# A change to a kernel

A Trainium2 kernel in Tile. Each change is traced through the code before it is run; then its result is given, and at the end why.

## The inputs

From the reference program:

~~~python
kernel_name = 'mk_gnn_preln_d4_gnn_r8_0e4945'
~~~

The reference program's inputs, by name, type and shape:

~~~text
x: float32 [12500, 128]
src: int32 [200000]
dst: int32 [200000]
edge_attr_3: float32 [200000, 3]
edge_attr_64: float32 [200000, 64]
edge_weight1: float32 [200000, 1]
L0_gnn_W: float32 [128, 128]
L0_gnn_att_src: float32 [128]
L0_gnn_att_dst: float32 [128]
L0_gnn_bias: float32 [128]
L0_gnn_We: float32 [64, 128]
L0_gnn_be: float32 [128]
L1_gnn_Wq: float32 [128, 128]
L1_gnn_bq: float32 [128]
L1_gnn_Wk: float32 [128, 128]
L1_gnn_bk: float32 [128]
L1_gnn_Wv: float32 [128, 128]
L1_gnn_bv: float32 [128]
L1_gnn_We1: float32 [128, 1]
L1_gnn_be1: float32 [128]
L1_gnn_We2: float32 [8, 128]
L1_gnn_be2: float32 [8]
L1_gnn_Wo: float32 [128, 128]
L1_gnn_bo: float32 [128]
L1_gnn_ln_g: float32 [128]
L1_gnn_ln_b: float32 [128]
L2_gnn_W: float32 [128, 128]
L2_gnn_b: float32 [128]
L3_gnn_W_self: float32 [128, 128]
L3_gnn_W_neigh: float32 [128, 128]
L3_gnn_b: float32 [128]
L3_gnn_gamma: float32 [128]
L3_gnn_beta: float32 [128]
~~~

## The kernel

This version passes the check below. Parts that the changes do not touch are left out, as marked.

~~~python
import math
from contextlib import ExitStack
import numpy as np
import concourse.bacc as bacc
import concourse.bass as bass
import concourse.tile as tile
from concourse import mybir
from concourse._compat import with_exitstack
from concourse.bass_utils import run_bass_kernel_spmd
F32 = mybir.dt.float32
I32 = mybir.dt.int32
BF16 = mybir.dt.bfloat16
F16 = mybir.dt.float16
AF = mybir.ActivationFunctionType
OP = mybir.AluOpType
AX = mybir.AxisListType
PE = mybir.EngineType.PE
DVE = mybir.EngineType.DVE
ACT = mybir.EngineType.Activation
SP = mybir.EngineType.SP
PSUM = bass.MemoryType.PSUM
DRAM = bass.MemoryType.DRAM
P = 128
D = 128
N = 12500
NB = (N + P - 1) // P
NP = NB * P
NFULL = N // P
NREST = N - NFULL * P
E = 200000
R = 1600
RC = -(-R // P)
H = 8
HD = D // H
ED = D + H + 1
PARTS = 2
PART = STORED = F16
SCALE = 4096.0
G = 4
W = 2 * G
NT = -(-((E + NB * (P - 1)) // P) // W) * W
NG = NT // G
IC = -(-NT // P)
NW = -(-E // (G * P))
TB = 16
NS = NB * TB
OV = 56
NV = (NS + OV) // W
SV = NS // W
ROW = D + 5
FEW = 16
SPLIT = 36 * P
CLASSES = 2 * FEW
COLS = (SPLIT // FEW, (NP - SPLIT) // FEW)
LATE = 155
BELOW = 2
BUCKETS = NB * CLASSES
BC = -(-BUCKETS // P)
AT_ONCE = 4
ZB = 7
KEY_BITS = 0x30000000
NOWHERE = NP
GROUPS = [(b, min(b + 4, NB)) for b in range(0, NB, 4)]
# ... lines 64 to 70 stand in the diff
    return [(b, min(b + 4, hi)) for b in range(lo, hi, 4)]
def chunk_sign(c, level):
    if level < 17:
        return 1 if c == RC - 1 or (c >> (level - 15)) & 1 else -1
    if level == 17:
        return 1 if c == RC - 1 or 4 <= c < 8 else -1
    return 1 if c >= 8 else -1
IN_RANGE = "the chip computes it as a count over the first 97 blocks"
class Net:
    def __init__(self, tc, a, out):
        self.tc, self.nc, self.a, self.out = tc, tc.nc, a, out
        self.banks = 1
    def rows(self, v, n, parts=P):
        return bass.AP(tensor=v.tensor, offset=v.offset, ap=[[0, parts], [1, n]])
    def column(self, v, n):
        return bass.AP(tensor=v.tensor, offset=v.offset, ap=[[1, n], [1, 1]])
    def transposed(self, psum, out, in_, n):
        m = in_.shape[1]
        p = self.bank(psum)[:, :P]
        self.nc.tensor.transpose(p[:m, :n], in_, self.ident[:n, :n])
        self.nc.vector.tensor_copy(out, p[:m, :n])
    def bank(self, psum):
        return psum.tile([P, 512 * self.banks], F32, name="bank", bufs=2)
    def constants(self, pool, temp, psum):
        nc, a = self.nc, self.a
        ij = pool.tile([P, P], I32, name="ij")
        nc.gpsimd.iota(ij, pattern=[[1, P]], base=0, channel_multiplier=-1)
        self.ident = pool.tile([P, P], F32, name="ident")
        nc.vector.tensor_scalar(self.ident, ij, 0.0, None, op0=OP.is_equal)
        self.iota = pool.tile([P, P], F32, name="iota")
        nc.gpsimd.iota(self.iota, pattern=[[1, P]], base=0, channel_multiplier=0,
                       allow_small_or_imprecise_dtypes=True)
        self.lane = pool.tile([P, 1], F32, name="lane")
        nc.gpsimd.iota(self.lane, pattern=[[0, 1]], base=0, channel_multiplier=1,
                       allow_small_or_imprecise_dtypes=True)
        self.ones = pool.tile([P, P], F32, name="ones")
        nc.vector.memset(self.ones, 1.0)
        self.iotab = pool.tile([P, P], BF16, name="iotab")
        nc.vector.tensor_copy(self.iotab, self.iota)
        self.eps = pool.tile([P, 1], F32, name="eps")
        nc.vector.memset(self.eps, 1e-5)
        self.w0 = pool.tile([P, D + 2], F32, name="w0")
        nc.sync.dma_start(self.w0[:, :D], a["L0_gnn_W"])
        att = temp.tile([P, 2], F32, name="att")
        nc.sync.dma_start(att[:, 0:1], self.column(a["L0_gnn_att_src"], D))
        nc.sync.dma_start(att[:, 1:2], self.column(a["L0_gnn_att_dst"], D))
        w0t = temp.tile([P, P], F32, name="w0t")
        self.transposed(psum, w0t, self.w0[:, :D], D)
        p = self.bank(psum)
        nc.tensor.matmul(p[:, :2], w0t, att, start=True, stop=True)
        nc.vector.tensor_copy(self.w0[:, D:], p[:, :2])
        self.bias0 = pool.tile([P, D], F32, name="bias0")
        nc.sync.dma_start(self.bias0, self.rows(a["L0_gnn_bias"], D))
    def later_constants(self, pool, temp, psum):
        nc, a = self.nc, self.a
        def row(name, key, n=D):
            t = pool.tile([P, n], F32, name=name)
            nc.sync.dma_start(t, self.rows(a[key], n))
            return t
        def col(name, key):
            t = pool.tile([P, 1], F32, name=name)
            nc.sync.dma_start(t, self.column(a[key], D))
            return t
        def weight(name, key, out=None, flip=True):
            shape = a[key].shape
            raw = temp.tile([P, D], F32, name="raw", bufs=2)
            nc.sync.dma_start(raw[:shape[0], :shape[1]], a[key])
# ... lines 138 to 260 left out
    def sort_constants(self, pool):
# ... lines 262 to 280 left out
        for c in range(RC):
            sign = float(np.prod([chunk_sign(c, level) for level in range(15, 19)]))
# ... lines 283 to 298 left out
    def store_rows(self, flat, t):
        nc = self.nc
        whole = (RC - 1) * P
        nc.sync.dma_start(bass.AP(tensor=flat.tensor, offset=flat.offset, ap=[[P, P], [P * P, RC - 1], [1, P]]),
                          t[:, :RC - 1, :])
        nc.sync.dma_start(bass.AP(tensor=flat.tensor, offset=flat.offset + whole * P,
                                  ap=[[P, R - whole], [1, P]]), t[:R - whole, RC - 1, :])
    def load_rows(self, t, flat):
        nc = self.nc
        whole = (RC - 1) * P
        nc.sync.dma_start(t[:, :RC - 1, :],
                          bass.AP(tensor=flat.tensor, offset=flat.offset, ap=[[P, P], [P * P, RC - 1], [1, P]]))
        nc.sync.dma_start(t[:R - whole, RC - 1, :],
                          bass.AP(tensor=flat.tensor, offset=flat.offset + whole * P, ap=[[P, R - whole], [1, P]]))
# ... lines 313 to 323 left out
    def pack_buckets(self, key, own, other, more):
# ... lines 325 to 330 left out
        nc.vector.tensor_scalar(more, own, float(COLS[0]), float(FEW), op0=OP.is_ge, op1=OP.mult)
# ... lines 332 to 339 left out
    def unpack_buckets(self, own, other, more, key):
# ... lines 341 to 347 left out
        nc.vector.scalar_tensor_tensor(other, other, float(FEW), more, op0=OP.mult, op1=OP.add)
        nc.vector.tensor_scalar(more, more, float(FEW), float(SPLIT - FEW), op0=OP.is_ge, op1=OP.mult)
        nc.vector.tensor_tensor(other, other, more, op=OP.add)
    def sort(self, work, psum, keys, aux=None):
        nc = self.nc
        at, ax = 0, 0
        def flat(t):
            return t.rearrange("p c e -> p (c e)")
        def exchange(pieces, rest=(), both=True):
            nonlocal at
            k, o = flat(keys[at]), flat(keys[1 - at])
            if aux:
                mask, first = self.bank(psum), self.bank(psum)
                swap = work.tile([P, RC * P // 2], F32, name="swap")
                v = flat(aux[ax])
# ... lines 363 to 395 left out
        def turn(dst, src, level):
            for c0 in range(0, RC, 4):
# ... lines 398 to 400 left out
                for j in range(n):
                    c = c0 + j
                    cols = flat(src)[:, c * P:c * P + rows]
# ... lines 404 to 414 left out
                else:
                    nc.scalar.activation(flat(dst)[:, c0 * P:c0 * P + rows], p[:, 0, :rows], AF.Copy)
# ... lines 417 to 463 left out
    def items(self, pool, keep, psum, name, own, first):
# ... lines 465 to 483 left out
        nc.vector.tensor_scalar(low, self.lane, float(P), None, op0=OP.mult)
# ... lines 485 to 487 left out
        nc.vector.scalar_tensor_tensor(row[:NB, :], row[:NB, :], float(P), inside[:NB, :], op0=OP.mult, op1=OP.add)
# ... lines 489 to 493 left out
        nc.vector.memset(start[:, NB:], float(E))
# ... lines 495 to 523 left out
        tiles = keep.tile([1, NT], I32, name=f"tiles{name}")
        pw = psum.tile([P, IC, 2], F32, name="pw")
        for c0 in range(0, NT, 512):
            m = min(512, NT - c0)
# ... lines 528 to 530 left out
            nc.vector.tensor_scalar(ti[:nb, :], ti[:nb, :], cols[:nb, 0:1], None, op0=OP.is_ge)
# ... lines 532 to 537 left out
        nc.vector.tensor_scalar(blk, pw[:, :, 0], float(P), None, op0=OP.mult)
# ... lines 539 to 541 left out
        nc.vector.tensor_scalar(at, at, add[:, 0:1], float(R - 1), op0=OP.add, op1=OP.min)
# ... lines 543 to 545 left out
    def fill(self, pool, psum, name, pairs, own, other, idx, place, extra=None, lanes=None):
        nc = self.nc
        _, blk, rows = pairs
        for c in range(IC):
            m = min(P, NT - c * P)
# ... lines 551 to 577 left out
    def one_hot(self, pool, place, bufs=3):
# ... lines 579 to 582 left out
    def turned(self, psum, pool, hot, bufs=2):
# ... lines 584 to 590 left out
    def add_to_blocks(self, psum, acc, hot, values, blocks, n, bufs=4):
# ... lines 592 to 618 left out
    def count_of(self, pool, on, n):
        t = pool.tile([1, 1], I32, name="count")
        self.nc.vector.tensor_scalar(t, on[0:1, :], float(n), None, op0=OP.mult)
# ... lines 622 to 646 left out
    def bucket_starts(self, work, take, keys, firsts, shifted, lanes, places, over):
# ... lines 648 to 687 left out
        nc.vector.scalar_tensor_tensor(row, row, float(P), inside, op0=OP.mult, op1=OP.add)
# ... lines 689 to 739 left out
    def buckets(self, work, psum, table, lanes, place, finish, classes=CLASSES, zb=ZB):
# ... lines 741 to 800 left out
    def sum_again(self, work, psum, acc, table, bins, over):
        nc = self.nc
        idx, place, tiles = bins
        count = self.count_of(work, over, NT)
# ... lines 805 to 824 left out
    def windows(self, pool, psum, dram, lists, own, other, rel, ownf, otherf, size, count, lanes):
# ... lines 826 to 839 left out
        nc.vector.tensor_scalar(base, p[:, :RC], float(NP - P - 1), None, op0=OP.min)
        based = dram.tile([1, RC * P], F32, name=f"based{size}")
        nc.sync.dma_start(bass.AP(tensor=based.tensor, offset=based.offset, ap=[[1, P], [P, RC], [1, 1]]),
                          base[:, :, None])
        line = pool.tile([1, count], F32, name="line")
        nc.sync.dma_start(line, bass.AP(tensor=based.tensor, offset=based.offset, ap=[[count * size, 1], [size, count]]))
# ... lines 846 to 848 left out
        for i, e in enumerate((P - 1, (E - 1) % P)):
            nc.vector.tensor_sub(far[:, i, :], ownf[:, :, e], base)
            nc.vector.tensor_scalar(valid[:, i, :], ownf[:, :, e], float(NOWHERE), None, op0=OP.is_lt)
        nc.vector.tensor_scalar(far, far, float(P), None, op0=OP.is_ge)
        nc.vector.tensor_mul(far, far, valid)
        some = pool.tile([P, 2 + len(PREP)], F32, name="somefar")
        nc.vector.tensor_reduce(some[:, 0:1], far.rearrange("p a c -> p (a c)"), axis=AX.X, op=OP.add)
        last = (NW - LATE) * G - 1
        nc.vector.scalar_tensor_tensor(some[:, 1:2], ownf[:, last // P, P - 1:], float(SPLIT),
                                       self.ident[:, last % P:last % P + 1], op0=OP.is_ge, op1=OP.mult)
        for i, (_, hi) in enumerate(PREP):
            row = min(2 * after_step(hi), NW) * G
            if hi == NB or row >= NW * G:
                nc.vector.memset(some[:, 2 + i:3 + i], 0.0)
            else:
                nc.vector.scalar_tensor_tensor(some[:, 2 + i:3 + i], ownf[:, row // P, 0:1], float(hi * P),
                                               self.ident[:, row % P:row % P + 1], op0=OP.is_lt, op1=OP.mult)
        p = self.bank(psum)
        nc.tensor.matmul(p[:, :2 + len(PREP)], self.ones, some, start=True, stop=True)
        nc.vector.tensor_scalar(self.found[size], p[:, 0:2], 0.5, None, op0=OP.is_gt)
        nc.vector.tensor_reduce(self.soon, p[:, 2:2 + len(PREP)], axis=AX.X, op=OP.max)
# ... lines 870 to 875 left out
        nc.vector.tensor_scalar(none, ownf[:, RC - 1, :], float(NOWHERE), -1000.0, op0=OP.is_ge, op1=OP.mult)
# ... lines 877 to 906 left out
    def source_tiles(self, pool, psum, bufs, short, oblocks, obases, keys, shifted, values, firsts, lanes, lengths):
        nc = self.nc
        flat = [t.rearrange("p c e -> p (c e)") for t in bufs]
        idx, place, length = flat[0].bitcast(I32), flat[3], flat[1]
# ... lines 911 to 913 left out
        f, below = flat[0][:, :R], flat[1].bitcast(BF16)[:, :R]
# ... lines 915 to 928 left out
        nc.vector.tensor_scalar(on, self.lane, float(NB), None, op0=OP.is_lt)
# ... lines 930 to 938 left out
        nc.vector.tensor_scalar(plus, part[:, 2:3], float(P), None, op0=OP.mult)
        nc.vector.tensor_scalar(later, self.lane, float(2 * TB), None, op0=OP.is_ge)
        nc.vector.tensor_scalar(more, self.lane, -2.0 * TB, float(P), op0=OP.add, op1=OP.mult)
# ... lines 942 to 958 left out
        nc.vector.scalar_tensor_tensor(start, count, float(P), inside, op0=OP.mult, op1=OP.add)
# ... lines 960 to 962 left out
        nc.vector.tensor_scalar(over, over, -float(TB * P - P + 1), 0.0, op0=OP.add, op1=OP.max)
# ... lines 964 to 975 left out
        nc.vector.tensor_scalar(take, self.iota, ends[:, 0:1], None, op0=OP.is_ge)
        nc.vector.tensor_scalar(past, self.iota, ends[:, 1:2], None, op0=OP.is_ge)
# ... lines 978 to 984 left out
        nc.vector.tensor_scalar(past[:, 0:1], ends[:, 0:1], -float(P), float(3 * TB * P), op0=OP.mult, op1=OP.add)
# ... lines 986 to 996 left out
        nc.vector.tensor_scalar(blk, p[:, RC:], -1.0, float(P), op0=OP.add, op1=OP.mult)
# ... lines 998 to 1018 left out
        for t, flat in ((short, lanes), (far, lengths)):
            nc.sync.dma_start(flat.rearrange("(c p) e -> p c e", p=P), t)
# ... lines 1021 to 1032 left out
    def source_pairs(self, pool, key, sown, sother):
        nc = self.nc
        first = pool.tile([P, RC], F32, name="firstp")
        with self.tc.tile_pool(name="unpack", bufs=1) as work:
# ... lines 1037 to 1042 left out
            nc.vector.memset(first, float(NOWHERE))
# ... lines 1044 to 1047 left out
    def pair_lists(self, pool, psum, name, own, other, first, *more):
        idx = pool.tile([P, NT], I32, name=f"idx{name}")
        place = pool.tile([P, NT], F32, name=f"place{name}")
# ... lines 1051 to 1055 left out
    def layer0_table(self, dram, pool, work, psum, acc, x):
# ... lines 1057 to 1066 left out
        for c0, c1 in CHUNKS:
            k = c1 - c0
            self.layernorm_stats(work, ln, c0, c1, x[:, c0:c1, :])
            for lo, hi in groups(c0, c1):
# ... lines 1071 to 1076 left out
            at = slice(c0, c1)
# ... lines 1078 to 1083 left out
            for b in range(c0, c1, 7):
# ... lines 1085 to 1091 left out
            nc.scalar.dma_start(tb_view[:, at, :], tb[:, at, :])
            nc.vector.tensor_max(own, own, acc[:, at, D + 3])
            nc.vector.tensor_mul(acc[:, at, :D + 1], acc[:, at, :D + 1], own[:, :, None].to_broadcast([P, k, D + 1]))
            nc.vector.memset(acc[:, at, D + 1:ROW], 0.0)
            yield None
        ends = work.tile([P, 4], F32, name="ends")
        both = asd.rearrange("p b c -> p c b")
        nc.vector.tensor_reduce(ends[:, 0:2], both, axis=AX.X, op=OP.max)
        nc.vector.tensor_reduce(ends[:, 2:4], both, axis=AX.X, op=OP.min)
        nc.vector.tensor_scalar(ends[:, 2:4], ends[:, 2:4], -1.0, None, op0=OP.mult)
        most = self.spread_max(work, psum, ends)
        least = pool.tile([P, 1], F32, name="least")
        nc.vector.tensor_scalar(least, most[:, 2:3], -1.0, None, op0=OP.mult)
        far = work.tile([P, 2], F32, name="far")
        nc.vector.tensor_max(far, most[:, 0:2], most[:, 2:4])
        wide = pool.tile([P, 1], F32, name="wide")
        nc.vector.tensor_add(wide, far[:, 0:1], far[:, 1:2])
        nc.vector.tensor_scalar(wide, wide, 60.0, None, op0=OP.is_gt)
        yield asd, least, wide
    def layer0_edges(self, work, psum, acc, lists, background, prep):
        nc = self.nc
        idx, place, mask, blocks, bases = lists
        n = D + 2
        self.banks = 2
        steps = background(psum)
        pts = psum.tile([P, 4, W, 3], F32, name="pt", bufs=1)
        for s in range(-(-NW // 2)):
            lo, two = s * W, min(2, NW - 2 * s)
            m = two * G
            rows = work.tile([P, W, ROW], F32, name="rows", bufs=5)
            for j in range(m):
                self.gather(rows[:, j, :], self.hw, idx, lo + j)
            lane = work.tile([P, W * P], BF16, name="lanes", bufs=3)
            nc.sync.dma_start(lane[:, :m * P], self.rows(self.dlanes[lo:lo + m, :], m * P))
            near = work.tile([P, 2, 3], BF16, name="near", bufs=4)
            for i, v in enumerate(self.blocks_of(bases, 2 * s, two, [SP], NP - P - 1)):
                nc.sync.dma_start(near[:, i, :], self.tb[bass.ds(v, P), :])
            b = self.blocks_of(blocks, 2 * s, two, [DVE], NB - 2)
            mine = work.tile([P, W, P], BF16, name="mine", bufs=2)
            nc.vector.tensor_scalar(mine.rearrange("p g e -> p (g e)")[:, :m * P], lane[:, :m * P], self.lane, None,
                                    op0=OP.is_equal)
            pt = pts[:, s % 4]
            for j in range(m):
                nc.tensor.matmul(pt[:, j, :], mine[:, j, :], near[:, j // G, :], start=True, stop=True)
            w = work.tile([P, W], F32, name="weight", bufs=3)
            nc.vector.tensor_reduce(w[:, :m], pt[:, :m, :], axis=AX.X, op=OP.add)
            nc.vector.tensor_mul(w[:, :m], w[:, :m], rows[:, :m, D + 2])
            nc.vector.tensor_max(w[:, :m], w[:, :m], rows[:, :m, D + 3])
            minus = work.tile([P, W], F32, name="minus", bufs=3)
            nc.vector.tensor_scalar(minus[:, :m], w[:, :m], -1.0, None, op0=OP.mult)
            nc.vector.reciprocal(rows[:, :m, D + 1], w[:, :m])
            hot = work.tile([P, W, P], F32, name="weights", bufs=2)
            for j in range(m):
                at = place[:, lo + j:lo + j + 1]
                if j % G < 3:
                    off = work.tile([P, P], BF16, name="off", bufs=8)
                    nc.scalar.activation(off, self.iotab, AF.Abs, bias=at, scale=-1.0)
                    nc.scalar.activation(hot[:, j, :], off, AF.Relu, bias=w[:, j:j + 1], scale=minus[:, j:j + 1])
                else:
                    nc.vector.tensor_scalar(hot[:, j, :], self.iota, at, w[:, j:j + 1], op0=OP.is_equal, op1=OP.mult)
            p = psum.tile([P, 2, n], F32, name="psum", bufs=2)
            for i in range(two):
                for j in range(i * G, i * G + G):
                    nc.tensor.matmul(p[:, i, :], hot[:, j, :], rows[:, j, :n], start=j % G == 0, stop=j % G == G - 1)
                d = acc[:, bass.ds(b[i], 2), :n]
                for h in range(2):
# ... lines 1158 to 1164 stand in the diff
            pass
        self.banks = 1
    def layer0_wide(self, pool, acc, asd, least, wide, edges):
        nc, tc = self.nc, self.tc
        m, n = ROW, D + 1
        nc.vector.tensor_max(wide, wide, self.sparse)
        once = self.count_of(pool, wide, 1)
        with tc.tile_pool(name="l01", bufs=1) as work, tc.tile_pool(name="ps01", bufs=1, space=PSUM) as psum, \
                tc.For_i(0, once, 1):
            dbins = self.pair_lists(work, psum, "d", *edges)
            tiles = dbins[2]
            top = work.tile([P, NB], F32, name="top")
            nc.vector.tensor_scalar(top, asd[:, :, 0], least, None, op0=OP.subtract)
            with tc.For_i(0, NT, G) as lo:
                i, q = self.tiles_at(work, dbins, lo)
                rows = work.tile([P, G, m], F32, name="rows")
                for j in range(G):
                    self.gather(rows[:, j, :], self.hw, i, j)
                over = work.tile([P, G], F32, name="over")
                nc.vector.tensor_scalar(over, rows[:, :, D + 4], least, None, op0=OP.subtract)
                spread = work.tile([P, G, P], F32, name="spread")
                p = psum.tile([P, G, P], F32, name="pspread")
                for j in range(G):
                    nc.vector.tensor_scalar(spread[:, j, :], self.iota, q[:, j:j + 1],
                                            over[:, j:j + 1], op0=OP.is_equal, op1=OP.mult)
                    nc.tensor.transpose(p[:, j, :], spread[:, j, :], self.ident)
                peak = work.tile([P, G], F32, name="peak")
                nc.vector.tensor_reduce(peak, p, axis=AX.X, op=OP.max)
                blocks = self.blocks_of(tiles, lo, G, [DVE])
                for j in range(G):
                    d = top[:, bass.ds(blocks[j], 1)]
                    nc.vector.tensor_max(d, d, peak[:, j:j + 1])
            at = work.tile([P, NB, 2], F32, name="at")
            nc.vector.tensor_copy(at[:, :, 0], asd[:, :, 1])
            nc.vector.tensor_scalar(top, top, least, None, op0=OP.add)
            nc.vector.tensor_add(top, top, asd[:, :, 1])
            nc.vector.scalar_tensor_tensor(at[:, :, 1], top, 0.2, top, op0=OP.mult, op1=OP.max)
            own = work.tile([P, NB], F32, name="ownv")
            nc.vector.tensor_add(own, asd[:, :, 0], asd[:, :, 1])
            nc.vector.scalar_tensor_tensor(own, own, 0.2, own, op0=OP.mult, op1=OP.max)
            nc.vector.tensor_sub(own, own, at[:, :, 1])
            nc.scalar.activation(own, own, AF.Exp)
            nc.sync.dma_start(acc[:, :, :m], self.hw.rearrange("(b p) d -> p b d", p=P))
            nc.vector.tensor_mul(acc[:, :, :n], acc[:, :, :n], own[:, :, None].to_broadcast([P, NB, n]))
            nc.vector.memset(acc[:, :, n:m], 0.0)
            v = work.tile([P, G, n + 1], F32, name="weighted")
            nc.vector.memset(v[:, :, n:], 1.0)
            with tc.For_i(0, NT, G) as lo:
                i, q = self.tiles_at(work, dbins, lo)
                rows = work.tile([P, G, m], F32, name="rows")
                for j in range(G):
                    self.gather(rows[:, j, :], self.hw, i, j)
                blocks = self.blocks_of(tiles, lo, G, [DVE, PE])
                hot = self.one_hot(work, q, bufs=1)
                mine = self.turned(psum, work, hot, bufs=1)
                p = psum.tile([P, G, 2], F32, name="pat")
                for j in range(G):
                    nc.tensor.matmul(p[:, j, :], mine[:, j, :],
                                     at[:, bass.ds(blocks[j], 1), :].rearrange("p a c -> p (a c)"),
                                     start=True, stop=True)
                z = work.tile([P, G], F32, name="z")
                nc.vector.tensor_add(z, p[:, :, 0], rows[:, :, D + 4])
                nc.vector.scalar_tensor_tensor(z, z, 0.2, z, op0=OP.mult, op1=OP.max)
                nc.vector.tensor_sub(z, z, p[:, :, 1])
                nc.vector.tensor_scalar_min(z, z, 61.0)
                w = work.tile([P, G], F32, name="w")
                nc.scalar.activation(w, z, AF.Exp)
                for j in range(G):
                    nc.scalar.activation(v[:, j, :n], rows[:, j, :n], AF.Copy, scale=w[:, j:j + 1])
                self.add_to_blocks(psum, acc, hot, v, blocks, n + 1, bufs=1)
    def layer1_tables(self, work, psum, acc, ln, views):
        nc = self.nc
# ... lines 1237 to 1256 stand in the diff
                for j in range(n):
                    h = work.tile([P, D], F32, name="h", bufs=2)
                    nc.scalar.activation(h, x[:, lo + j, :], AF.Relu, bias=ln[1][:, c0 + lo + j:c0 + lo + j + 1],
                                         scale=ln[0][:, c0 + lo + j:c0 + lo + j + 1])
# ... lines 1261 to 1267 stand in the diff
                    p = bank()[:, :3 * D]
                    nc.tensor.matmul(p, self.onesb, self.parts, start=True, stop=False)
                    nc.tensor.matmul(p, ht[:, j, :], self.qkv, start=False, stop=True)
                    nc.scalar.activation(q[:, j, 0, :], p[:, :D], AF.Copy)
# ... lines 1272 to 1278 stand in the diff
    def cutoff(self, cut, turns, length):
        nc = self.nc
        nc.vector.tensor_scalar(turns, length, 0.1, None, op0=OP.mult)
        nc.vector.tensor_copy(cut, turns)
        nc.vector.scalar_tensor_tensor(cut, cut, -10.0, length, op0=OP.mult, op1=OP.add)
        nc.scalar.activation(cut, cut, AF.Sin, scale=math.pi / 10.0)
        nc.vector.tensor_mul(cut, cut, cut)
        nc.vector.tensor_scalar(cut, cut, -1.0, 1.0, op0=OP.mult, op1=OP.add)
        nc.vector.scalar_tensor_tensor(cut, length, 5.0, cut, op0=OP.is_lt, op1=OP.mult)
    def attention(self, work, psum, kvt, qd, acc, weighted, lists, length, cut, every):
        nc = self.nc
        idx, place, void, oblocks, obases = lists
        lengths, lanes = self.by_tile
        state = [{} for _ in range(NV)]
        wide = [P, W, H]
        pbs = psum.tile([P, 2, W, 2, H], F32, name="pb")
        def at(g):
            return slice(g * W, g * W + W)
        def spread(t, g):
            return bass.AP(tensor=t.tensor, offset=t.offset + g * W * P, ap=[[0, P], [1, W * P]])
        def load(g):
            s = state[g]
            s["near"] = work.tile([P, W * P], F32, name="near", bufs=3)
            nc.sync.dma_start(s["near"], spread(lengths, g))
            s["lanes"] = work.tile([P, W * P], F16, name="lanes", bufs=4)
            nc.sync.dma_start(s["lanes"], spread(lanes, g))
        def query(g):
            s = state[g]
            if g >= SV:
                q = work.tile([P, W, 2 * D], F16, name="queries", bufs=2)
                for j, base in enumerate(self.blocks_of(obases, (g - SV) * W, W, [SP], NP - P)):
                    nc.sync.dma_start(q[:, j, :], qd[bass.ds(base, P), :])
                s["query"] = [q[:, j, :] for j in range(W)]
            elif g % 2 == 0:
                q = work.tile([P, 2 * D], F16, name="query", bufs=3)
                b = g * W // TB
                nc.sync.dma_start(q, qd[b * P:b * P + P, :])
                s["query"] = [q] * W
            else:
                s["query"] = state[g - 1]["query"]
        def take(g):
            s = state[g]
            s["rows"] = [work.tile([P, G, 2 * D], F32, name="rows", bufs=10) for _ in range(W // G)]
            for j in range(W):
                self.gather(s["rows"][j // G][:, j % G, :], kvt, idx, g * W + j)
        def near(g):
            t = state[g]["near"]
            nc.scalar.activation(t, t, AF.Tanh, bias=self.be1, scale=self.we1)
        def mine(g):
            s = state[g]
            s["mine"] = []
            for i in range(W // G):
                t = work.tile([P, G, P], F16, name="mine", bufs=4)
                nc.vector.tensor_scalar(t.rearrange("p g e -> p (g e)"), s["lanes"][:, i * G * P:(i + 1) * G * P],
                                        self.lane, None, op0=OP.is_equal)
                s["mine"].append(t)
        def hot(g, i):
            s = state[g]
            t = work.tile([P, G, P], F32, name=f"hot{i}", bufs=2)
            p = place[:, g * W + i * G:g * W + (i + 1) * G]
            if i == 0:
                off = work.tile([P, G, P], BF16, name="off", bufs=2)
                for j in range(G):
                    nc.scalar.activation(off[:, j, :], self.iotab, AF.Abs, bias=p[:, j:j + 1], scale=-1.0)
                nc.scalar.activation(t, off, AF.Relu, bias=self.ones[:, 0:1], scale=-1.0)
            else:
                nc.vector.tensor_tensor(t, self.iotap[:, None, :].to_broadcast([P, G, P]),
# ... lines 1346 to 1363 left out
        def logits(g):
# ... lines 1365 to 1376 left out
            nc.vector.tensor_mul(lg, lg, cut[:, c, None].to_broadcast(wide))
# ... lines 1378 to 1426 left out
    def attend(self, work, psum, kvt, q, acc, v, idx, place, length, cut, void, near, lanes, tiles, lo, top=None,
# ... lines 1428 to 1462 left out
        nc.vector.tensor_mul(lg, lg, cut[:, :, None].to_broadcast([P, G, H]))
# ... lines 1464 to 1482 left out
    def layer1_edges(self, pool, kvt, qd, acc, lists, length, cut, slength, pairs, background):
# ... lines 1484 to 1488 left out
        nc.vector.memset(every, -1e30)
        with tc.tile_pool(name="l1a", bufs=1) as work, tc.tile_pool(name="ps11", bufs=1, space=PSUM) as psum:
# ... lines 1491 to 1493 left out
            with tc.manual_schedule():
                steps = background(work, lambda: both[:, 1, :])
                for i, _ in enumerate(self.attention(work, psum, kvt, qd, acc, weighted, lists, length, cut, every)):
# ... lines 1497 to 1509 left out
        nc.vector.tensor_scalar(near, near, -60.0, None, op0=OP.is_ge)
# ... lines 1511 to 1515 left out
        count = self.count_of(pool, far, NT)
        shift = pool.tile([P, H], F32, name="shift")
        with tc.For_i(0, once, 1), ExitStack() as stack:
            nc.vector.memset(acc, 0.0)
            nc.vector.memset(every, -1e30)
            tlengths, tlanes = self.by_tile
            with tc.tile_pool(name="l1p", bufs=1) as lists1, tc.tile_pool(name="ps14", bufs=1, space=PSUM) as psum:
                tlength = lists1.tile([P, NT], F32, name="tlength")
                idx, place, tiles = self.pair_lists(lists1, psum, "s", *self.source_pairs(lists1, *pairs), (slength, tlength, tlengths), tlanes)
                tcut = lists1.tile([P, NT], F32, name="tcut")
                tvoid = lists1.tile([P, NT], F32, name="tvoid")
                nc.vector.tensor_scalar(tcut, place, -1.0, float(P - 1), op0=OP.mult, op1=OP.add)
                nc.vector.tensor_max(tcut, tcut, place)
                nc.vector.tensor_scalar(tvoid, tcut, float(P - 1), -1e30, op0=OP.is_gt, op1=OP.mult)
                self.cutoff(tcut, lists1.tile([P, NT], I32, name="turns"), tlength)
# ... lines 1531 to 1535 left out
            def again(work, psum, lo, **more):
# ... lines 1537 to 1539 left out
                p, n, c, u = (work.tile([P, G], F32, name=f"{name}a") for name in ("place", "length", "cut", "void"))
# ... lines 1541 to 1548 left out
            with tc.tile_pool(name="ps13", bufs=1, space=PSUM) as psum:
                with tc.For_i(0, NT, G) as lo:
# ... lines 1551 to 1554 left out
            with tc.tile_pool(name="ps13", bufs=1, space=PSUM) as psum:
                with tc.For_i(0, NT, G) as lo:
# ... lines 1557 to 1563 left out
    def layer1_out(self, x, ln, acc, eps):
        nc, tc = self.nc, self.tc
        with tc.tile_pool(name="l1c", bufs=2) as work, tc.tile_pool(name="ps13", bufs=2, space=PSUM) as psum:
            nc.vector.tensor_copy(self.outdeg, acc[:, :, D + H])
            rden = work.tile([P, NB, H], F32, name="rden", bufs=1)
            ln2 = self.layernorm(work, "inner")
            for c0, c1 in CHUNKS:
                nc.vector.tensor_add(rden[:, c0:c1, :], acc[:, c0:c1, D:D + H],
                                     eps[:, None, :].to_broadcast([P, c1 - c0, H]))
                nc.vector.reciprocal(rden[:, c0:c1, :], rden[:, c0:c1, :])
                inner = work.tile([P, CHUNK, D], F32, name="inner")
                for lo, hi in groups(c0, c1):
# ... lines 1576 to 1579 left out
                    nc.vector.tensor_mul(o[:, :k].rearrange("p g (h d) -> p g h d", h=H),
                                         acc[:, lo:hi, :D].rearrange("p g (h d) -> p g h d", h=H),
                                         rden[:, lo:hi, :, None].to_broadcast([P, k, H, HD]))
# ... lines 1583 to 1594 left out
                self.layernorm_stats(work, ln2, c0, c1, inner)
                for lo, hi in groups(c0, c1):
# ... lines 1597 to 1602 left out
                yield c0, c1
# ... lines 1604 to 1608 left out
        taken, groups_in, per = 0, NV * W // G, TB // G
# ... lines 1610 to 1643 left out
    def layer2_table(self, dram, pool, x, acc, chunks):
# ... lines 1645 to 1647 left out
        with tc.tile_pool(name="l20", bufs=1) as work:
            ln, scaled = self.layernorm(work), self.layernorm(work, "scaled")
            for c0, c1 in chunks:
# ... lines 1651 to 1655 left out
                self.layernorm_stats(work, ln, c0, c1, x[:, c0:c1, :])
                self.scale(scaled, ln, c0, c1, dinv)
                for lo, hi in groups(c0, c1):
# ... lines 1659 to 1685 left out
    def layer2_out(self, x, acc, y, dinv):
        nc, tc = self.nc, self.tc
        y_view = y.rearrange("(b p) d -> p b d", p=P)
        with tc.tile_pool(name="l2o", bufs=2) as work, tc.tile_pool(name="ps23", bufs=2, space=PSUM) as psum:
            by = work.tile([P, NB], F32, name="by", bufs=1)
            nc.vector.tensor_scalar(by, dinv, 1.0 / SCALE, None, op0=OP.mult)
            for c0, c1 in CHUNKS:
                more = work.tile([P, CHUNK, D], F32, name="more", bufs=3)
                nc.sync.dma_start(more[:, :c1 - c0], y_view[:, c0:c1, :])
                for lo, hi in groups(c0, c1):
# ... lines 1696 to 1709 left out
                yield c0, c1
    def layer3_table(self, dram, keep, x, chunks):
# ... lines 1712 to 1720 left out
        with tc.tile_pool(name="l3t", bufs=1) as pool, tc.tile_pool(name="ps3t", bufs=1, space=PSUM) as psum:
# ... lines 1722 to 1730 left out
            for c0, c1 in chunks:
                self.layernorm_stats(pool, ln, c0, c1, x[:, c0:c1, :])
                self.scale(table_ln, ln, c0, c1)
                for lo, hi in groups(c0, c1):
# ... lines 1735 to 1739 left out
    def late_sums(self, keep, work, psum, table, lists):
# ... lines 1741 to 1747 left out
        nc.vector.tensor_scalar(slot, slot, float(low), float(low), op0=OP.max, op1=OP.subtract)
# ... lines 1749 to 1811 left out
                    p = psum.tile([P, 512], F32, name="py").rearrange("p (b e) -> p b e", e=P)
# ... lines 1813 to 1817 left out
                    p = psum.tile([P, 512], F32, name="py")[:, :k * P].rearrange("p (b e) -> p b e", e=P)
# ... lines 1819 to 1825 left out
                p = psum.tile([P, 512], F32, name="py")[:, :COLS[0]]
# ... lines 1827 to 1851 left out
            mult = pool.tile([P, 1], F32, name="mult")
# ... lines 1853 to 1894 left out
def gnn(ctx: ExitStack, tc: tile.TileContext, a, out):
    nc = tc.nc
    net = Net(tc, a, out)
    dram = ctx.enter_context(tc.tile_pool(name="dram", bufs=1, space=DRAM))
    keep = ctx.enter_context(tc.tile_pool(name="keep", bufs=1))
    net.spare = dram.tile([1, G * P], F32, name="spare")
    net.spare16 = dram.tile([1, G * P], F16, name="spare16")
    net.indeg = keep.tile([P, NB], F32, name="indeg")
    net.outdeg = keep.tile([P, NB], F32, name="outdeg")
# ... lines 1904 to 1908 left out
    bufs = [late.tile([P, RC, P], F32, name=f"list{i}") for i in range(5)]
    flat = [t.rearrange("p c e -> p (c e)") for t in bufs]
# ... lines 1911 to 1917 left out
    net.load_x = load_x
    def rows(name, dtype):
        return dram.tile([R, P], dtype, name=name)
    net.found = {n: keep.tile([P, 2], F32, name=f"found{n}") for n in (G, W)}
    net.sparse = net.found[G][:, 0:1]
    net.early = keep.tile([P, 1], F32, name="early")
    net.soon = keep.tile([P, 1], F32, name="soon")
    with tc.tile_pool(name="x00", bufs=1, side="right") as xpool, tc.tile_pool(name="bin", bufs=1) as pool, \
# ... lines 1926 to 1941 left out
        nc.tensor.matmul(count, net.ones, some, start=True, stop=True)
        nc.vector.tensor_scalar(some, count, 0.5, None, op0=OP.is_gt)
        unsorted = net.count_of(pool, some, 1)
        with tc.tile_pool(name="dsort", bufs=1) as more, tc.For_i(0, unsorted, 1):
            keys = [more.tile([P, RC, P], F32, name=f"keyd{i}") for i in range(2)]
            net.pack(keys[0], own, other)
            *_, (key, _) = net.sort(more, psum, keys)
            net.unpack(own, other, key)
        net.store_rows(down, own)
        net.store_rows(dother, other)
        dfirst = keep.tile([P, RC], F32, name="dfirst")
        nc.vector.memset(dfirst, float(NOWHERE))
        nc.vector.tensor_copy(dfirst[:, :RC - 1], own[:, :RC - 1, 0])
        nc.vector.tensor_copy(dfirst[:R - (RC - 1) * P, RC - 1:], own[:R - (RC - 1) * P, RC - 1, 0:1])
        edges = down, dother, dfirst
        lists = (dlist.tile([P, R], I32, name="idxd"), dlist.tile([P, R], F32, name="placed"),
                 dlist.tile([P, NW, 2], F32, name="mask"), dlist.tile([1, NW], I32, name="firstb"),
                 dlist.tile([1, NW], I32, name="based"))
        net.dlanes = rows("dlanes", BF16)
        with tc.tile_pool(name="l00", bufs=1) as work, tc.tile_pool(name="ps00", bufs=1, space=PSUM) as psum2:
            table = net.layer0_table(dram, dlist, work, psum2, acc, x)
            scores = None
            for _ in net.windows(work, psum, dram, lists, own, other, falls, bufs[3], bufs[4], G, NW,
                                 net.dlanes):
                scores = next(table, None) or scores
            for more in table:
                scores = more or scores
            asd, least, wide = scores
            nc.vector.tensor_max(net.early, net.found[G][:, 0:1], net.found[G][:, 1:2])
    late_lists = [dram.tile(shape, dtype, name=f"late{i}") for i, (shape, dtype) in enumerate(
        (([P, LATE * G], I32), ([P, LATE * G], F32), ([P, LATE, 2], F32), ([1, LATE], I32)))]
    for t, f in zip(late_lists, (lists[0][:, (NW - LATE) * G:NW * G], lists[1][:, (NW - LATE) * G:NW * G],
                                 lists[2][:, NW - LATE:, :], lists[3][:, NW - LATE:])):
        nc.sync.dma_start(t, f)
    dbins = tuple(dram.tile(shape, dtype, name=f"far{i}")
                  for i, (shape, dtype) in enumerate((([P, NT], I32), ([P, NT], F32), ([1, NT], I32))))
    net.sbins = tuple(dram.tile(shape, dtype, name=f"fars{i}")
                      for i, (shape, dtype) in enumerate((([P, NT], I32), ([P, NT], F32), ([1, NT], I32))))
    net.by_place = tuple(dram.tile([P, NT], F32, name=f"byplace{i}") for i in range(3))
    sown, sother, slength = rows("sown", I32), rows("sother", I32), rows("slength", F32)
    skeys, firsts = dram.tile([R + 1, P], I32, name="skeys"), dram.tile([1, R], F32, name="firsts_")
    shifted, shiftedl = (bass.AP(tensor=t.tensor, offset=t.offset, ap=[[1, n * P], [1, 1]])
                         for t, n in ((skeys, R + 1), (slength, R)))
    net.by_tile = dram.tile([NT, P], F32, name="lengths"), dram.tile([NT, P], F16, name="slanest")
    oblocks, obases = (late.tile([1, OV], I32, name=name) for name in ("oblocks", "obases"))
    sort_pool = sort_open.enter_context(tc.tile_pool(name="ssort", bufs=1, side="right"))
    keys, aux = bufs[:2], bufs[2:4]
    short = sort_pool.tile([P, RC, P], F16, name="shortt")
    def background(psum):
        own, other = keys[1].bitcast(I32), aux[1].bitcast(I32)
        net.load_edges(own, a["src"], NOWHERE)
        net.load_edges(other, a["dst"], 0)
        net.pack_buckets(keys[0], own, other, aux[0].bitcast(I32))
        net.load_edges(aux[0], a["edge_weight1"], 0.0)
        yield from net.later_constants(keep, sort_pool, psum)
        for r in net.sort(sort_pool, psum, keys, aux):
            if r:
                key, length = r
            yield
        net.store_rows(skeys, key.bitcast(I32))
        net.store_rows(slength, length)
        nc.sync.dma_start(skeys[R:R + 1, :], key[R - (RC - 1) * P - 1:R - (RC - 1) * P, RC - 1, :].bitcast(I32))
        whole = (RC - 1) * P
        nc.sync.dma_start(bass.AP(tensor=firsts.tensor, offset=firsts.offset, ap=[[1, P], [P, RC - 1], [1, 1]]),
                          key[:, :RC - 1, 0:1])
        nc.sync.dma_start(bass.AP(tensor=firsts.tensor, offset=firsts.offset + whole, ap=[[1, R - whole], [1, 1]]),
                          key[:R - whole, RC - 1, 0:1])
# ... lines 2009 to 2014 stand in the diff
    views = tuple(t.rearrange("(b p) d -> p b d", p=P) for t in (kvt, qd, xd))
    xd_view = views[2]
    ln = net.layernorm(late)
    with tc.tile_pool(name="l02", bufs=1) as work, tc.tile_pool(name="ps02", bufs=2, space=PSUM) as psum:
        tables = net.layer1_tables(work, psum, acc, ln, views)
# ... lines 2020 to 2026 stand in the diff
            pass
    sort_open.close()
    net.layer0_wide(dlist, acc, asd, least, wide, edges)
    nc.vector.tensor_copy(net.indeg, acc[:, :, D + 1])
    nc.vector.tensor_max(wide, wide, net.soon)
    once = net.count_of(dlist, wide, 1)
    with tc.tile_pool(name="l1t", bufs=1) as work, tc.tile_pool(name="ps10", bufs=1, space=PSUM) as psum, \
            tc.For_i(0, once, 1):
        for _ in net.layer1_tables(work, psum, acc, ln, views):
            pass
    dopen.close()
    slists = flat[0].bitcast(I32), flat[3], flat[4].bitcast(BF16)[:, :NT]
    lengthst, cut = flat[1], flat[2]
    pairs = skeys[:R, :], sown, sother
    eps = late.tile([P, H], F32, name="eps8")
    lanes = dram.tile([BC * P, P], F16, name="lanes")
    places = dram.tile([P, BC, P], F32, name="places")
# ... lines 2044 to 2051 stand in the diff
    net.iotac = xpool.tile([P, max(COLS)], F16, name="iotac")
    nc.gpsimd.iota(net.iotac, pattern=[[1, max(COLS)]], base=0, channel_multiplier=0,
                   allow_small_or_imprecise_dtypes=True)
    x = xpool.tile([P, NB, D], F32, name="x")
    for lo, hi in CHUNKS:
        nc.scalar.dma_start(x[:, lo:hi, :], xd_view[:, lo:hi, :])
    zt, dinv = net.layer2_table(dram, late, x, acc, net.layer1_out(x, ln, acc, eps))
    y = net.layer2_edges(dram, zt, acc, edges, dbins, (*slists[:2], oblocks), pairs, lanes, places, over,
                         [flat[1], flat[2]])
    table = net.layer3_table(dram, xpool, x, net.layer2_out(x, acc, y, dinv))
    lateopen.close()
    accopen.close()
    net.layer3(ctx.enter_context(tc.tile_pool(name="l3y", bufs=1)), x, table, dbins, lanes, places, late_lists)
INPUTS = [
    "x", "src", "dst", "edge_weight1",
    "L0_gnn_W", "L0_gnn_att_src", "L0_gnn_att_dst", "L0_gnn_bias",
    "L1_gnn_Wq", "L1_gnn_bq", "L1_gnn_Wk", "L1_gnn_bk", "L1_gnn_Wv", "L1_gnn_bv",
    "L1_gnn_We1", "L1_gnn_be1", "L1_gnn_We2", "L1_gnn_be2", "L1_gnn_Wo", "L1_gnn_bo",
    "L1_gnn_ln_g", "L1_gnn_ln_b",
    "L2_gnn_W", "L2_gnn_b",
    "L3_gnn_W_self", "L3_gnn_W_neigh", "L3_gnn_b", "L3_gnn_gamma", "L3_gnn_beta",
]
def kernel(**inputs):
    nc = bacc.Bacc("TRN2", target_bir_lowering=False, num_devices=1)
    arrays, aps = {}, {}
    for name in INPUTS:
        v = np.ascontiguousarray(inputs[name])
        arrays[f"in_{name}"] = v
        aps[name] = nc.dram_tensor(f"in_{name}", v.shape, mybir.dt.from_np(v.dtype), kind="ExternalInput").ap()
    out = nc.dram_tensor("out_0", (N, D), F32, kind="ExternalOutput").ap()
    with tile.TileContext(nc) as tc:
        gnn(tc, aps, out)
    r = run_bass_kernel_spmd(nc, [arrays], core_ids=[0])
    return np.asarray(r.results[0]["out_0"])
~~~

## The check

Each version is built for the chip and then run in the instruction-level simulator with its race detector on. The run must end, and the outputs must be finite and agree with the reference within bounds. A version can fail by a data race, a semaphore race, a deadlock, NaN or inf, wrong values, a read of memory that it has not written, or a refusal by the build. The simulator fills memory that was never written with NaN and refuses most reads of bytes that still belong to an earlier tile. Tile gives a tile its slot at its first write; tiles of one tag take their slots in the order in which the code first writes them, while other ready work may be reordered; a deadlock over slots is found when the kernel is built.

## Change 1, to the kernel above

~~~diff
--- before.py
+++ after.py
@@ -64,7 +64,7 @@
 CHUNK = 14
 CHUNKS = [(b, b + CHUNK) for b in range(0, NB, CHUNK)]
 STEP = 7
-PREP = [(b, b + STEP) for b in range(0, NB, STEP)]
+PREP = [(b, b + STEP) for b in range(0, NB - STEP, STEP)] + [(NB - STEP, NB - 3), (NB - 3, NB)]
 def after_step(hi):
     return min(-(-NW // 2), int(NW * math.sqrt(min(1.0, hi * P / N)) / 2) + 3)
 def groups(lo, hi):
@@ -1158,7 +1158,7 @@
                     nc.vector.scalar_tensor_tensor(d[:, h, :], p[:, i, :], mask[:, 2 * s + i, h:h + 1], d[:, h, :],
                                                    op0=OP.mult, op1=OP.add)
             next(steps, None)
-            if s % 3 == 1:
+            if s % 6 == 1:
                 next(steps, None)
             prep(s)
         for _ in steps:
@@ -1237,20 +1237,20 @@
         kv_view, q_view, xd_view = views
         bank = lambda: psum.tile([P, 4 * D], F32, name="prep", bufs=1)
         for c0, c1 in PREP:
-            yield c0
+            yield c1
             k = c1 - c0
-            x = work.tile([P, STEP, D], F32, name="x", bufs=2)
+            x = work.tile([P, STEP, D], F32, name="x", bufs=2)[:, :k]
             self.load_x(x, c0, c1)
-            rden = work.tile([P, STEP], F32, name="rden", bufs=2)
+            rden = work.tile([P, STEP], F32, name="rden", bufs=2)[:, :k]
             nc.vector.reciprocal(rden, acc[:, c0:c1, D])
             for b in range(k):
                 nc.vector.scalar_tensor_tensor(x[:, b, :], acc[:, c0 + b, :D], rden[:, b:b + 1], x[:, b, :],
                                                op0=OP.mult, op1=OP.add)
                 if b % 3 == 2:
-                    yield c0
+                    yield c1
             nc.scalar.dma_start(xd_view[:, c0:c1, :], x)
             self.layernorm_stats(work, ln, c0, c1, x)
-            yield c0
+            yield c1
             for lo in range(0, k, 4):
                 n = min(4, k - lo)
                 p = bank()
@@ -1261,7 +1261,7 @@
                     nc.tensor.transpose(p[:, j * P:(j + 1) * P], h, self.ident)
                 ht = work.tile([P, 4, P], F32, name="ht", bufs=2)
                 nc.scalar.activation(ht[:, :n].rearrange("p j e -> p (j e)"), p[:, :n * P], AF.Copy)
-                yield c0
+                yield c1
                 kv = work.tile([P, 4, 2 * D], F32, name="kv", bufs=1)
                 q = work.tile([P, 4, 2, D], F16, name="qparts", bufs=1)
                 for j in range(n):
@@ -1272,7 +1272,7 @@
                     nc.vector.tensor_sub(q[:, j, 1, :], p[:, :D], q[:, j, 0, :])
                     nc.scalar.activation(kv[:, j, :], p[:, D:], AF.Copy)
                     if j % 2:
-                        yield c0
+                        yield c1
                 at = slice(c0 + lo, c0 + lo + n)
                 nc.sync.dma_start(kv_view[:, at, :], kv[:, :n, :])
                 nc.sync.dma_start(q_view[:, at, :], q[:, :n].rearrange("p b h d -> p b (h d)"))
@@ -2009,6 +2009,10 @@
         yield
         yield from net.source_tiles(sort_pool, psum, bufs, short, oblocks, obases, skeys[:R, :], shifted, shiftedl,
                                     firsts, net.by_tile[1], net.by_tile[0])
+        net.cutoff(flat[2], flat[4].bitcast(I32), flat[1])
+        yield
+        nc.vector.tensor_scalar(flat[4].bitcast(BF16)[:, :NT], flat[3], float(P), -1e30, op0=OP.is_ge, op1=OP.mult)
+        yield
     xd = dram.tile([NP, D], F32, name="xd")
     kvt = dram.tile([NP, 2 * D], F32, name="kvt")
     qd = dram.tile([NP, 2 * D], F16, name="qd")
@@ -2020,7 +2024,7 @@
         due = [next(tables)]
         def prep(s):
             for _ in range(2):
-                if due and s >= after_step(due[0] + STEP) and due[0] + STEP < NB:
+                if due and s >= after_step(due[0]) and due[0] < NB:
                     due[:] = [v for v in [next(tables, None)] if v is not None]
         net.layer0_edges(work, psum, acc, lists, background, prep)
         for _ in tables:
@@ -2044,8 +2048,6 @@
     def background(work, take):
         yield from net.bucket_starts(work, take, skeys[:R, :], firsts, shifted, lanes, places, over)
     with tc.tile_pool(name="lg", bufs=1) as pool:
-        net.cutoff(cut, flat[4].bitcast(I32), lengthst)
-        nc.vector.tensor_scalar(slists[2], slists[1], float(P), -1e30, op0=OP.is_ge, op1=OP.mult)
         nc.vector.tensor_copy(eps, net.layer1_edges(pool, kvt, qd, acc, (*slists, oblocks, obases), lengthst, cut,
                                                     slength, pairs, background))
     xpool = ctx.enter_context(tc.tile_pool(name="x", bufs=1))
~~~

### Trace

1. The diff in order.
 - `PREP`: the last group of 7 blocks becomes a group of 4 and one of 3; it touches `some`, `p[:, 2:2 + len(PREP)]`, `self.soon` and the loop of `layer1_tables`.
 - `s % 6`: background steps are pulled less often.
 - `layer1_tables`: yields `c1` instead of `c0`; `x` and `rden` become slices `[:, :k]` of tiles whose shapes and tags stay.
 - Background: `cutoff` (flat[4] as I32, flat[2], flat[1]) and the void mask (flat[4] as BF16, flat[3]) come after `source_tiles`.
 - `prep(s)`: gates on `due[0]` rather than `due[0] + STEP`.
 - `layer1_edges`: the two old statements are removed before the call.

2. `PREP` values. NB = ceil(12500/128) = 98. `range(0, 91, 7)` gives 0, 7, ..., 84, that is 13 groups ending with (84, 91). Then come (91, 95) and (95, 98). All 98 blocks are covered once, in 15 groups instead of 14.

3. Do the checks in `windows` still fit? `some` is [P, 2 + 15] by its own `len(PREP)`, and the matmul output is 17 columns of one bank. `found` takes columns 0:2 and `soon` reduces 2:17. Every column is written: two before the loop, and 15 inside it by memset or the comparison.

4. The new comparison. NW = ceil(200000/512) = 391, so there are 196 steps. For hi = 95, 95*128/12500 = 0.9728, its root 0.9863, times 195.5 = 192.8, so `after_step` = 195. Then row = 390*4 = 1560, below 1564, and the else branch runs: `ownf[:, 12, 0:1]` with `self.ident[:, 24:25]`. RC = 13, so chunk 12 exists. Global row 1536 + 24 = 1560 is below R = 1600, and its first edge, 199680, is below E. Can the other partitions of chunk 12 be unwritten? The same function reads all of `ownf[:, RC - 1, :]` for `none`, and `ownf[:, :, e]` for both values of e. The filling lines are left out, but those printed reads span the same partitions, and one includes element 0. For hi = 98 the memset branch runs. For hi = 91 the row is 2*191*4 = 1528, as before.

5. Is the gate in `prep` equivalent? Before, a group was allowed from `after_step(c0 + 7)` while c0 + 7 < 98. Now it is from `after_step(c1)` while c1 < 98. For 7-block groups these are the same numbers: (0, 7) uses 7 both times, (42, 49) uses 49, (84, 91) uses 91. The first `yield c1` precedes every read of `acc` in the group, so the gate also holds at a group's start. `(91, 95)` opens at s = 195, the last trip, where `two` = min(2, 391 - 390) = 1. `prep(s)` follows that trip's accumulations, so every window has already been added. `(95, 98)` has `due[0] < NB` false and runs in `for _ in tables`, after `layer0_edges` returns.

6. Could an early table be made from incomplete sums? The group (91, 95) begins after the final window in program order, and Tile orders the reads of `acc` behind those writes. If the comparison in step 4 fires, `soon` raises `wide` and the tables are rebuilt from the same `acc`, into the same DRAM rows. That costs work but leaves values right.

7. The short groups through `layer1_tables`. For k = 4: `x` is [P, 4, 128], `rden` [P, 4], `acc[:, 91:95, D]` [P, 4]; b runs 0..3, and lo = 0 with n = 4. For k = 3: b runs 0..2, n = 3, and the store covers blocks 95..97. `xd_view[:, c0:c1, :]` matches the sliced `x` in both. Without the slice the shapes would disagree; with it they do not. Tile sizes and buffer counts stay unchanged, so no slot grows.

8. Do `load_x` and `layernorm_stats` accept a slice? The body of `load_x` is left out; it receives c0 and c1. `layernorm_stats` is already called with `x[:, c0:c1, :]`, a sliced operand. Nothing printed ties either to seven blocks. The partial last block, 84 rows of block 97, still lies in a group ending at NB. The bodies are unseen, so a small residue stays.

9. Pacing. `s % 6 == 1` is true 33 times in 196 trips instead of 65, so the loop makes 229 calls of `next` rather than 261. `for _ in steps: pass` would drain any remainder while `self.banks` is still 2 and the psum pool is open. The work is therefore all traced, including the new tail.

10. The moved cutoff: are its inputs final? `source_tiles` names `idx, place, length = flat[0].bitcast(I32), flat[3], flat[1]`; the moved lines run after `yield from` has exhausted it. `lengthst, cut = flat[1], flat[2]` and `slists` name these same buffers. NT = 1664 and RC*P = 1664, so the shapes agree.

11. Does anything overwrite flat[1] to flat[4] between the new place and `layer1_edges`? Afterwards come the last trips of `layer0_edges`, the remaining tables, `layer0_wide`, the copy of `indeg`, the conditional rebuild and the pool closings. `layer0_wide` uses `acc`, `asd`, `dlist` and its own pools; the tables use `work`, `ln`, `acc` and DRAM. None names `bufs`. The `bufs` tiles come from `late`, which stays open when `sort_open` and `dopen` close.

12. Does the move clobber live data? `bufs[3]` and `bufs[4]` were handed to `windows`, whose loop was exhausted before `layer0_edges`. The sort uses `bufs[:4]` and is exhausted before `source_tiles`. Any last scratch reads there precede the new writes in program order, and Tile's access history supplies the waits.

13. Order inside the tail. `cutoff` writes I32 turns in flat[4], copies them to flat[2], then computes from flat[2] and flat[1]. The mask then writes the first half of flat[4] as BF16. This overlap is a write after a read of one tile, which Tile tracks; the removed order was identical.

14. Engine legality. All operands are SBUF tiles on VectorE and ScalarE, unchanged. `AF.Sin` now sits amid Abs and Relu activations. The Trainium skill says an activation missing from the active set gives wrong values silently, and that a compiler pass puts the load before each activation needing one. The argument stays within about ±π/2 as before.

15. Names. The generator's `flat` is the list in `gnn`; the local `flat` names elsewhere are in other functions. The later `def background(work, take)` comes after the first generator is consumed.

16. Weighing. No fault is found. The riskiest access is the early write of flat[2] and flat[4], closed by the exhausted `yield from net.source_tiles` before it and the absence of later writers up to `layer1_edges`. Hidden `load_x` with short groups is the residue. The forecast is a pass.

Verdict before the run: it passes the check (chance of passing: 89 in 100).

### Result

The version passed the check.

## Why change 1 passed

A near version was refused by the build:

~~~text
AssertionError: reciprocal free size mismatch: AP[0] has 7 elements per partition, AP[1] has 4 elements per partition
  line 2029, in gnn: net.layer0_edges(work, psum, acc, lists, background, prep)
  line 1163, in layer0_edges: prep(s)
  line 2028, in prep: due[:] = [v for v in [next(tables, None)] if v is not None]
  line 1245, in layer1_tables: nc.vector.reciprocal(rden, acc[:, c0:c1, D])
~~~

From that version to this one:

~~~diff
--- before.py
+++ after.py
@@ -1159,5 +1159,5 @@
                                                    op0=OP.mult, op1=OP.add)
             next(steps, None)
-            if s % 3 == 1:
+            if s % 6 == 1:
                 next(steps, None)
             prep(s)
@@ -1240,7 +1240,7 @@
             yield c1
             k = c1 - c0
-            x = work.tile([P, STEP, D], F32, name="x", bufs=2)
+            x = work.tile([P, STEP, D], F32, name="x", bufs=2)[:, :k]
             self.load_x(x, c0, c1)
-            rden = work.tile([P, STEP], F32, name="rden", bufs=2)
+            rden = work.tile([P, STEP], F32, name="rden", bufs=2)[:, :k]
             nc.vector.reciprocal(rden, acc[:, c0:c1, D])
             for b in range(k):
~~~

The new `PREP` ends with (91, 95) and (95, 98), groups of 4 and 3 blocks, while `x` and `rden` are still allocated `STEP` = 7 wide. `reciprocal` needs equal free sizes, a rule that comes from the message. With `[:, :k]`, `rden` has 4 columns beside `acc[:, 91:95, D]`, then 3 beside `acc[:, 95:98, D]`.

The near version lacked both slices. It was refused with "7 elements per partition" against 4, at `nc.vector.reciprocal(rden, acc[:, c0:c1, D])`. Its traceback passes through `prep`, so the (91, 95) group was entered inside `layer0_edges`. The message pins only the `rden` slice. The call to `load_x` was traced before it without refusal. The store `xd_view[:, c0:c1, :]` from an unsliced 7-block `x` was not reached (not run). The `s % 6` difference does not bear on the refusal.

The gate stays sound because `yield c1` feeds `after_step(due[0])`. That gives the old numbers for 7-block groups and s = 195 for (91, 95), after the last window is added. (95, 98) is held back by `due[0] < NB`.

The moved `cutoff` and mask follow the exhausted `source_tiles`, which names flat[0], flat[3] and flat[1]. No printed line writes flat[1] to flat[4] between there and `layer1_edges`.

The trace in hindsight. The forecast was right. Step 7 decided it, and the near version's message confirms for `rden`, not for `x`, its claim that without the slice the shapes would disagree; steps 5 and 10 to 13 closed the gate and the moved cutoff. Step 8 rested on the left-out bodies of `load_x` and `layernorm_stats`, and the passing build settles that they accept short groups. Step 4 relied on left-out lines that fill `ownf`, and step 14's sine range on how the product written to the I32 `turns` rounds. The pass found no fault in the simulator in either place, and says nothing of the chip.

To carry over. When a loop's fixed group size becomes variable, check that every full-width tile used whole beside a `c0:c1` slice is cut to the group's length, and that any gate using the old size now uses the group's real end.
